# A change to a kernel

A Trainium2 kernel in Tile. Each change is traced through the code before it is run; then its result is given, and at the end why.

## The inputs

From the reference program:

~~~python
kernel_name = 'mk_recurrent_d1_jaxref_r2_9a3359'
_drawn_inputs = setup_inputs
def setup_inputs(seed: int=0):
    np.random.seed(seed)
    _w = jnp.asarray
    def _L0_attn_setup():
        import jax, jax.numpy as jnp
        import numpy as np
        D_MODEL = 512
        N_HEADS = 16
        D_K = D_MODEL // N_HEADS
        WINDOW = 256
        NEG_INF = -1e+30
        key = jax.random.key(seed)
        ks = jax.random.split(key, 9)
        d = D_MODEL
        scale = 0.02
        return {'x': jax.random.normal(ks[0], (1, 1024, d), dtype=jnp.float32), 'Wq': jax.random.normal(ks[1], (d, d), dtype=jnp.float32) * scale, 'bq': jax.random.normal(ks[2], (d,), dtype=jnp.float32) * scale, 'Wk': jax.random.normal(ks[3], (d, d), dtype=jnp.float32) * scale, 'bk': jax.random.normal(ks[4], (d,), dtype=jnp.float32) * scale, 'Wv': jax.random.normal(ks[5], (d, d), dtype=jnp.float32) * scale, 'bv': jax.random.normal(ks[6], (d,), dtype=jnp.float32) * scale, 'Wo': jax.random.normal(ks[7], (d, d), dtype=jnp.float32) * scale, 'bo': jax.random.normal(ks[8], (d,), dtype=jnp.float32) * scale}
    _L0_attn_in = _L0_attn_setup()
    def _L0_ffn_setup():
        import jax, jax.numpy as jnp
        import numpy as np
        MAX_VAL = 100.0
        key = jax.random.key(seed)
        k1, k2, k3 = jax.random.split(key, 3)
        B, S, D_IN, D_OUT = (4, 4096, 512, 512)
        x = jax.random.normal(k1, (B, S, D_IN), dtype=jnp.float32)
        weights = jax.random.normal(k2, (D_OUT, D_IN), dtype=jnp.float32)
        scale = jnp.ones((D_OUT,), dtype=jnp.float32)
        bias = jax.random.normal(k3, (D_OUT,), dtype=jnp.float32)
        return {'x': x, 'weights': weights, 'scale': scale, 'bias': bias}
    _L0_ffn_in = _L0_ffn_setup()
    _d = {'L0_attn_x': _L0_attn_in['x'], 'L0_attn_Wq': _L0_attn_in['Wq'], 'L0_attn_bq': _L0_attn_in['bq'], 'L0_attn_Wk': _L0_attn_in['Wk'], 'L0_attn_bk': _L0_attn_in['bk'], 'L0_attn_Wv': _L0_attn_in['Wv'], 'L0_attn_bv': _L0_attn_in['bv'], 'L0_attn_Wo': _L0_attn_in['Wo'], 'L0_attn_bo': _L0_attn_in['bo'], 'L0_ffn_weights': _L0_ffn_in['weights'], 'L0_ffn_scale': _L0_ffn_in['scale'], 'L0_ffn_bias': _L0_ffn_in['bias']}
    _x0 = _d['L0_attn_x']
    _d['L0_attn_x'] = jax.random.normal(jax.random.fold_in(jax.random.key(seed), 1), (8, 1024, 512), dtype=_x0.dtype)
    del _x0
    return _d
def setup_inputs(seed=0):
    import zlib
    import numpy as np
    out = dict(_drawn_inputs(seed))
    spreads = {'L0_ffn_scale': (1.0, 0.2)}
    factors = {'L0_attn_bq': 22.212, 'L0_attn_bk': 64.0, 'L0_ffn_bias': 3.253}
    for name, (base, spread) in spreads.items():
        noise = np.random.default_rng([zlib.crc32(name.encode()), seed]).standard_normal(out[name].shape)
        drawn = base * np.exp(spread * noise) if base else spread * noise
        out[name] = jnp.asarray(drawn.astype(out[name].dtype))
    for name, factor in factors.items():
        out[name] = (out[name] * factor).astype(out[name].dtype)
    return out
~~~

## The kernel

This version passes the check below.

~~~python
import math
from contextlib import ExitStack
import concourse.bass as bass
import concourse.tile as tile
from concourse import mybir
from concourse.masks import make_causal_mask, make_identity
from concourse._compat import with_exitstack
F32 = mybir.dt.float32
AF = mybir.ActivationFunctionType
ALU = mybir.AluOpType
P = 128
B = 8
L = 1024
D = 512
H = 16
DK = D // H
WINDOW = 256
NT = L // P
NC = D // P
NK = NT // 2
EPS = 1e-5
MAX_VAL = 100.0
MASKED = 1e30
assert WINDOW == 2 * P
@with_exitstack
def tile_gated_window_attention(
    ctx: ExitStack,
    tc: tile.TileContext,
    x: bass.AP,
    wq: bass.AP,
    bq: bass.AP,
    wk: bass.AP,
    bk: bass.AP,
    wv: bass.AP,
    bv: bass.AP,
    wo: bass.AP,
    bo: bass.AP,
    fw: bass.AP,
    fscale: bass.AP,
    fbias: bass.AP,
    out: bass.AP,
):
    nc = tc.nc
    PSUM = bass.MemoryType.PSUM
    const = ctx.enter_context(tc.tile_pool(name="const", bufs=1))
    xpool = ctx.enter_context(tc.tile_pool(name="xpool", bufs=12))
    seq = ctx.enter_context(tc.tile_pool(name="seq", bufs=1))
    heads = ctx.enter_context(tc.tile_pool(name="heads", bufs=2))
    probs = ctx.enter_context(tc.tile_pool(name="probs", bufs=8))
    probsT = ctx.enter_context(tc.tile_pool(name="probsT", bufs=3))
    tmp = ctx.enter_context(tc.tile_pool(name="tmp", bufs=6))
    small = ctx.enter_context(tc.tile_pool(name="small", bufs=6))
    ps_s = ctx.enter_context(tc.tile_pool(name="ps_s", bufs=2, space=PSUM))
    ps_t = ctx.enter_context(tc.tile_pool(name="ps_t", bufs=3, space=PSUM))
    ps_a = ctx.enter_context(tc.tile_pool(name="ps_a", bufs=1, space=PSUM))
    def bank(name):
        return ps_t.tile([P, 512], F32, tag="bank", name=name)
    def temp(name):
        return tmp.tile([P, 512], F32, tag="tmp", name=name)
    copies = [0]
    def evacuate(dst, src):
        copies[0] += 1
        if copies[0] % 2:
            nc.vector.tensor_copy(dst, src)
        else:
            nc.scalar.copy(dst, src)
    xt = {}
    def load_x(b, it):
        t = xpool.tile([P, D], F32, tag="x", name=f"x_{b}_{it}")
        nc.sync.dma_start(t, x[b, it * P : (it + 1) * P, :])
        xt[b, it] = t
    for it in range(4):
        load_x(0, it)
    ident = const.tile([P, P], F32, name="ident")
    make_identity(nc, ident)
    neg_half = const.tile([P, 4], F32, name="neg_half")
    nc.gpsimd.memset(neg_half, -0.5)
    mask = const.tile([P, 2, NK, P], F32, name="mask")
    nc.gpsimd.memset(mask[:, 0], 0.0)
    make_causal_mask(nc, mask[:, 1, 0, :], MASKED)
    for k in range(1, NK):
        nc.gpsimd.tensor_copy(mask[:, 1, k, :], mask[:, 1, 0, :])
    bq_c = const.tile([P, NC], F32, name="bq_c")
    bk_c = const.tile([P, NC], F32, name="bk_c")
    with nc.allow_non_contiguous_dma(reason="two 2 KiB bias vectors, once"):
        nc.scalar.dma_start(bq_c, bq.rearrange("(c p) -> p c", p=P))
        nc.scalar.dma_start(bk_c, bk.rearrange("(c p) -> p c", p=P))
    rows = {}
    for name, src in (("bv", bv), ("bo", bo), ("fscale", fscale), ("fbias", fbias)):
        t = const.tile([P, D], F32, name=f"{name}_r")
        nc.scalar.dma_start(t, src.partition_broadcast(P))
        rows[name] = t
    wT = {}
    def load_weight(name, src):
        stage = []
        for half in range(2):
            t = probs.tile([P, 2, D], F32, tag="p", name=f"{name}_{half}")
            nc.scalar.dma_start(
                t, src[half * 2 * P : (half + 1) * 2 * P, :].rearrange("(o p) d -> p o d", p=P)
            )
            stage.append(t)
        dst = const.tile([P, NC, D], F32, name=f"{name}T")
        for c in range(NC):
            ps = bank(f"{name}T_{c}")
            for o in range(NC):
                nc.tensor.transpose(
                    ps[:, o * P : (o + 1) * P],
                    stage[o // 2][:, o % 2, c * P : (c + 1) * P],
                    ident,
                )
            if name == "fw":
                nc.vector.tensor_scalar(dst[:, c, :], ps, 0.0, 2.0, ALU.is_ge, ALU.mult)
                nc.vector.tensor_scalar(dst[:, c, :], dst[:, c, :], -1.0, None, ALU.add)
            else:
                evacuate(dst[:, c, :], ps)
        wT[name] = dst
    for name, src in (("wv", wv), ("fw", fw), ("wq", wq), ("wk", wk), ("wo", wo)):
        load_weight(name, src)
    xnT = {}
    def layer_norm(b, its):
        if b not in xnT:
            xnT[b] = seq.tile([P, NC, L], F32, tag="xnT", name=f"xnT_{b}")
        n = len(its)
        mv = small.tile([P, 4, 2], F32, tag="mv", name=f"mv_{b}_{its[0]}")
        for i, it in enumerate(its):
            st = small.tile([P, 6], F32, tag="st", name=f"st_{b}_{it}")
            nc.vector.bn_stats(st, xt[b, it])
            nc.vector.bn_aggr(mv[:, i, :], st)
        rstd = small.tile([P, 4], F32, tag="rstd", name=f"rstd_{b}_{its[0]}")
        nc.vector.tensor_scalar(rstd[:, :n], mv[:, :n, 1], EPS, None, ALU.add)
        nc.gpsimd.tensor_tensor(rstd[:, :n], rstd[:, :n], neg_half[:, :n], ALU.pow)
        for i, it in enumerate(its):
            xn = temp(f"xn_{b}_{it}")
            nc.vector.tensor_scalar(
                xn, xt[b, it], mv[:, i, 0:1], rstd[:, i : i + 1], ALU.subtract, ALU.mult
            )
            ps = bank(f"xnT_ps_{b}_{it}")
            for c in range(NC):
                nc.tensor.transpose(
                    ps[:, c * P : (c + 1) * P], xn[:, c * P : (c + 1) * P], ident
                )
            evacuate(
                xnT[b][:, :, it * P : (it + 1) * P],
                ps.rearrange("p (c t) -> p c t", c=NC),
            )
    vt, gt, qt, kt = {}, {}, {}, {}
    def project_tokens(ps, b, it, w):
        for c in range(NC):
            nc.tensor.matmul(
                ps,
                lhsT=xnT[b][:, c, it * P : (it + 1) * P],
                rhs=w[:, c, :],
                start=(c == 0),
                stop=(c == NC - 1),
            )
    def values(b):
        v = seq.tile([P, NT, D], F32, tag="v", name=f"v_{b}")
        for it in range(NT):
            ps = bank(f"v_ps_{b}_{it}")
            project_tokens(ps, b, it, wT["wv"])
            nc.vector.tensor_tensor(v[:, it, :], ps, rows["bv"], ALU.add)
        vt[b] = v
    def gates(b):
        g = seq.tile([P, NT, D], F32, tag="g", name=f"g_{b}")
        for it in range(NT):
            ps = bank(f"y_ps_{b}_{it}")
            project_tokens(ps, b, it, wT["fw"])
            y = temp(f"y_{b}_{it}")
            nc.vector.tensor_tensor(y, ps, rows["fscale"], ALU.mult)
            nc.gpsimd.tensor_tensor(y, y, rows["fbias"], ALU.add)
            nc.vector.tensor_scalar(y, y, MAX_VAL, -MAX_VAL, ALU.min, ALU.max)
            e = temp(f"e_{b}_{it}")
            nc.vector.scalar_tensor_tensor(e, y, -1.0, y, ALU.mult, ALU.min)
            nc.scalar.activation(e, e, AF.Exp)
            nc.vector.scalar_tensor_tensor(g[:, it, :], y, 0.0, e, ALU.is_ge, ALU.max)
            nc.vector.tensor_scalar(e, e, 1.0, None, ALU.add)
            nc.vector.reciprocal(e, e)
            nc.gpsimd.tensor_tensor(e, y, e, ALU.mult)
            nc.gpsimd.tensor_tensor(g[:, it, :], g[:, it, :], e, ALU.mult)
        gt[b] = g
    def queries_keys(b, g):
        q = heads.tile([P, L], F32, tag="qa", name=f"q_{b}_{g}", bufs=5)
        k = heads.tile([P, L], F32, tag="k", name=f"k_{b}_{g}")
        for dst, w, bias in ((q, wT["wq"], bq_c), (k, wT["wk"], bk_c)):
            for half in range(2):
                cols = slice(half * 512, (half + 1) * 512)
                ps = bank(f"qk_ps_{b}_{g}_{half}")
                for c in range(NC):
                    nc.tensor.matmul(
                        ps,
                        lhsT=w[:, c, g * P : (g + 1) * P],
                        rhs=xnT[b][:, c, cols],
                        start=(c == 0),
                        stop=(c == NC - 1),
                    )
                if dst is q:
                    nc.vector.tensor_scalar(
                        q[:, cols], ps, bias[:, g : g + 1], -1.0 / math.sqrt(DK),
                        ALU.add, ALU.mult,
                    )
                else:
                    nc.scalar.activation(
                        k[:, cols], ps, AF.Identity, bias=bias[:, g : g + 1], scale=1.0
                    )
        qt[b, g] = q
        kt[b, g] = k.rearrange("p (t two j) -> p two t j", two=2, j=P)
    aT = {}
    class Group:
        def __init__(self, b, g, c):
            self.b, self.g, self.c = b, g, c
            self.njt = NK * (1 + c)
            self.sums = small.tile([P, NK, 4], F32, tag="sums", name=f"sums_{b}_{g}_{c}")
            self.av = None
    def scores(grp, pt, h, k):
        b, g, c, njt = grp.b, grp.g, grp.c, grp.njt
        it = 2 * k + c
        hs = slice(h * DK, (h + 1) * DK)
        ps = ps_s.tile([P, 2, 512], F32, tag="s", name=f"s_{b}_{g}_{c}_{h}_{k}")
        for par in range(1 + c):
            nc.tensor.matmul(
                ps[:, par, :],
                lhsT=qt[b, g][hs, it * P : (it + 1) * P],
                rhs=kt[b, g][hs, par, :, :],
                start=True,
                stop=True,
            )
        low = small.tile([P, 1], F32, tag="low", name=f"low_{b}_{g}_{c}_{h}_{k}")
        n = njt * P
        nc.vector.tensor_tensor_reduce(
            out=pt[:, :n],
            in0=ps.rearrange("p a j -> p (a j)")[:, :n],
            in1=mask.rearrange("p a t j -> p (a t j)")[:, 2 * NK * P - n :],
            scale=1.0,
            scalar=3.0e38,
            op0=ALU.add,
            op1=ALU.min,
            accum_out=low,
        )
        nc.scalar.activation(
            pt[:, :n], pt[:, :n], AF.Exp, bias=low, scale=-1.0,
            accum_out=grp.sums[:, k, h : h + 1],
        )
    def transpose_probs(unit, slot):
        grp, hp, kp, pts = unit
        ps = bank(f"pT_ps_{grp.b}_{grp.g}_{grp.c}_{hp}_{kp}_{slot}")
        for hh in range(2):
            for kk in range(2):
                o = (hh * 2 + kk) * P
                nc.tensor.transpose(
                    ps[:, o : o + P], pts[hh, kk][:, slot * P : (slot + 1) * P], ident
                )
        pT = probsT.tile([P, 512], F32, tag="pT", name=f"pT_{grp.b}_{grp.g}_{grp.c}_{hp}_{kp}_{slot}")
        evacuate(pT, ps)
        return pT
    def attend(unit, slot, pT):
        grp, hp, kp, _ = unit
        b, g, c = grp.b, grp.g, grp.c
        if grp.av is None:
            grp.av = ps_a.tile([P, 512], F32, tag="av", name=f"av_{b}_{g}_{c}")
        jt = 2 * (slot % NK) + slot // NK
        for hh in range(2):
            h = 2 * hp + hh
            nc.tensor.matmul(
                grp.av[h * DK : (h + 1) * DK, kp * 256 : (kp + 1) * 256],
                lhsT=vt[b][:, jt, g * P + h * DK : g * P + (h + 1) * DK],
                rhs=pT[:, hh * 256 : (hh + 1) * 256],
                start=(slot == 0),
                stop=(slot == grp.njt - 1),
            )
    def normalise(grp):
        b, g, c = grp.b, grp.g, grp.c
        if (b, g) not in aT:
            aT[b, g] = heads.tile([P, L], F32, tag="qa", name=f"aT_{b}_{g}", bufs=5)
        r = temp(f"r_{b}_{g}_{c}")
        nc.vector.reciprocal(
            r.rearrange("p (n d) -> p n d", d=DK),
            grp.sums.rearrange("p k h -> p (k h)").unsqueeze(2).to_broadcast([P, NK * 4, DK]),
        )
        ps = bank(f"rT_ps_{b}_{g}_{c}")
        for k in range(NK):
            nc.tensor.transpose(ps[:, k * P : (k + 1) * P], r[:, k * P : (k + 1) * P], ident)
        rT = temp(f"rT_{b}_{g}_{c}")
        nc.scalar.copy(rT, ps)
        nc.vector.tensor_tensor(aT[b, g][:, c * 512 : (c + 1) * 512], grp.av, rT, ALU.mult)
    pending = []
    ready = []
    def drain_ready():
        while ready:
            unit, slot, pT, last = ready.pop(0)
            attend(unit, slot, pT)
            if last:
                normalise(unit[0])
    def drain_pending(count):
        for _ in range(min(count, len(pending))):
            unit, slot, last = pending.pop(0)
            ready.append((unit, slot, transpose_probs(unit, slot), last))
    def attention(b, g, c):
        grp = Group(b, g, c)
        for hp in range(2):
            for kp in range(2):
                pts = {}
                per_step = -(-len(pending) // 4)
                for kk in range(2):
                    for hh in range(2):
                        pt = probs.tile(
                            [P, L], F32, tag="p", name=f"p_{b}_{g}_{c}_{hp}_{kp}_{hh}_{kk}"
                        )
                        pts[hh, kk] = pt
                        scores(grp, pt, 2 * hp + hh, 2 * kp + kk)
                        drain_ready()
                        drain_pending(per_step)
                unit = (grp, hp, kp, pts)
                end = hp == 1 and kp == 1
                for slot in range(grp.njt):
                    pending.append((unit, slot, end and slot == grp.njt - 1))
    def flush():
        while pending or ready:
            drain_pending(2)
            drain_ready()
    def output(b, it):
        ps = bank(f"o_ps_{b}_{it}")
        col = (it % 2) * 512 + (it // 2) * P
        for g in range(NC):
            nc.tensor.matmul(
                ps,
                lhsT=aT[b, g][:, col : col + P],
                rhs=wT["wo"][:, g, :],
                start=(g == 0),
                stop=(g == NC - 1),
            )
        s = temp(f"s_{b}_{it}")
        nc.vector.tensor_tensor(s, ps, rows["bo"], ALU.add)
        nc.gpsimd.tensor_tensor(s, s, gt[b][:, it, :], ALU.mult)
        nc.gpsimd.tensor_tensor(s, s, xt[b, it], ALU.add)
        nc.sync.dma_start(out[b, it * P : (it + 1) * P, :], s)
    for it in range(4, NT):
        load_x(0, it)
    layer_norm(0, [0, 1, 2, 3])
    layer_norm(0, [4, 5, 6, 7])
    for b in range(B):
        more = b + 1 < B
        if more:
            for it in range(4):
                load_x(b + 1, it)
        values(b)
        gates(b)
        queries_keys(b, 0)
        for g in range(NC):
            attention(b, g, 0)
            if g + 1 < NC:
                queries_keys(b, g + 1)
            elif more:
                layer_norm(b + 1, [0, 1, 2, 3])
            attention(b, g, 1)
        flush()
        for it in range(NT):
            output(b, it)
            if more and it < 4:
                load_x(b + 1, 4 + it)
        if more:
            layer_norm(b + 1, [4, 5, 6, 7])
_INS = [
    "L0_attn_x",
    "L0_attn_Wq",
    "L0_attn_bq",
    "L0_attn_Wk",
    "L0_attn_bk",
    "L0_attn_Wv",
    "L0_attn_bv",
    "L0_attn_Wo",
    "L0_attn_bo",
    "L0_ffn_weights",
    "L0_ffn_scale",
    "L0_ffn_bias",
]
_OUTS = [((B, L, D), "float32")]
def kernel(**inputs):
    import numpy as _np
    import concourse.bacc as _bacc
    import concourse.tile as _tile
    from concourse import mybir as _mybir
    from concourse.bass_utils import run_bass_kernel_spmd as _run
    nc = _bacc.Bacc("TRN2", target_bir_lowering=False, num_devices=1)
    arrays, args = {}, []
    for name in _INS:
        a = _np.ascontiguousarray(inputs[name])
        arrays[f"in_{name}_dram"] = a
        args.append(
            nc.dram_tensor(
                f"in_{name}_dram", a.shape, _mybir.dt.from_np(a.dtype), kind="ExternalInput"
            ).ap()
        )
    for i, (shape, dtype) in enumerate(_OUTS):
        dt = _mybir.dt.from_np(_np.dtype(dtype))
        args.append(nc.dram_tensor(f"out_{i}_dram", shape, dt, kind="ExternalOutput").ap())
    with _tile.TileContext(nc) as tc:
        tile_gated_window_attention(tc, *args)
    r = _run(nc, [arrays], core_ids=[0])
    got = tuple(r.results[0][f"out_{i}_dram"] for i in range(len(_OUTS)))
    return got[0]
~~~

## The check

Each version is built for the chip and then run in the instruction-level simulator with its race detector on. The run must end, and the outputs must be finite and agree with the reference within bounds. A version can fail by a data race, a semaphore race, a deadlock, NaN or inf, wrong values, a read of memory that it has not written, or a refusal by the build. The simulator fills memory that was never written with NaN and refuses most reads of bytes that still belong to an earlier tile. Tile gives a tile its slot at its first write; tiles of one tag take their slots in the order in which the code first writes them, while other ready work may be reordered; a deadlock over slots is found when the kernel is built.

## Change 1, to the kernel above

~~~diff
--- before.py
+++ after.py
@@ -3,11 +3,13 @@
 import concourse.bass as bass
 import concourse.tile as tile
 from concourse import mybir
-from concourse.masks import make_causal_mask, make_identity
+from concourse.masks import make_identity
 from concourse._compat import with_exitstack
 F32 = mybir.dt.float32
+BF16 = mybir.dt.bfloat16
 AF = mybir.ActivationFunctionType
 ALU = mybir.AluOpType
+AX = mybir.AxisListType
 P = 128
 B = 8
 L = 1024
@@ -17,11 +19,29 @@
 WINDOW = 256
 NT = L // P
 NC = D // P
-NK = NT // 2
+NH = P // DK
+HALF = 512
 EPS = 1e-5
 MAX_VAL = 100.0
-MASKED = 1e30
-assert WINDOW == 2 * P
+MASKED = -1e30
+LOWEST = -3.0e38
+SCALE = 1.0 / math.sqrt(DK)
+NW = L // WINDOW
+MT = P // NW
+assert MT == 32 and DK == 32 and NW == 4
+S_QUADS = [
+    [(4, 0, 512)],
+    [(5, 0, 512)],
+    [(6, 0, 512)],
+    [(7, 0, 512)],
+    [(7, 512, 1024)],
+    [(4, 512, 640), (6, 512, 896)],
+    [(5, 512, 768), (1, 0, 256)],
+    [(3, 0, 512)],
+    [(0, 0, 128), (2, 0, 384)],
+]
+T_QUADS = [(1, [0]), (1, [1]), (1, [2]), (1, [3]), (1, [4]), (1, [5, 7]), (1, [6]),
+           (0, [0]), (0, [1, 3]), (0, [2])]
 @with_exitstack
 def tile_gated_window_attention(
     ctx: ExitStack,
@@ -42,21 +62,75 @@
 ):
     nc = tc.nc
     PSUM = bass.MemoryType.PSUM
-    const = ctx.enter_context(tc.tile_pool(name="const", bufs=1))
-    xpool = ctx.enter_context(tc.tile_pool(name="xpool", bufs=12))
-    seq = ctx.enter_context(tc.tile_pool(name="seq", bufs=1))
-    heads = ctx.enter_context(tc.tile_pool(name="heads", bufs=2))
-    probs = ctx.enter_context(tc.tile_pool(name="probs", bufs=8))
-    probsT = ctx.enter_context(tc.tile_pool(name="probsT", bufs=3))
-    tmp = ctx.enter_context(tc.tile_pool(name="tmp", bufs=6))
-    small = ctx.enter_context(tc.tile_pool(name="small", bufs=6))
-    ps_s = ctx.enter_context(tc.tile_pool(name="ps_s", bufs=2, space=PSUM))
-    ps_t = ctx.enter_context(tc.tile_pool(name="ps_t", bufs=3, space=PSUM))
-    ps_a = ctx.enter_context(tc.tile_pool(name="ps_a", bufs=1, space=PSUM))
-    def bank(name):
-        return ps_t.tile([P, 512], F32, tag="bank", name=name)
+    def pool(name, bufs, **kw):
+        return ctx.enter_context(tc.tile_pool(name=name, bufs=bufs, **kw))
+    const = pool("const", 1)
+    xpool = pool("xpool", 4)
+    xres = pool("xres", 2)
+    seq = pool("seq", 2)
+    vpool = pool("vpool", 16)
+    qk = pool("qk", 3)
+    heads = pool("heads", 5)
+    probs = pool("probs", 2)
+    tmp = pool("tmp", 4)
+    parts = pool("parts", 2)
+    rows_p = pool("rows", 2)
+    small = pool("small", 4)
+    spill = pool("spill", 2, space=bass.MemoryType.DRAM)
+    ps_q = pool("ps_q", 1, space=PSUM)
+    ps_a = pool("ps_a", 1, space=PSUM)
+    ps_t = pool("ps_t", 2, space=PSUM)
+    def bank(name, dtype=F32, n=512):
+        return ps_t.tile([P, n], dtype, tag="bank", name=name)
     def temp(name):
-        return tmp.tile([P, 512], F32, tag="tmp", name=name)
+        return tmp.tile([P, D], F32, tag="tmp", name=name)
+    def tokens(a, b, it):
+        return a[b].rearrange("(w m) d -> m w d", w=NW)[it * MT : (it + 1) * MT]
+    xt = {}
+    def load_x(b, it):
+        t = xpool.tile([P, D], F32, tag="x", name=f"x_{b}_{it}")
+        nc.sync.dma_start(t, tokens(x, b, it))
+        xt[b, it] = t
+    for it in range(4):
+        load_x(0, it)
+    ident = const.tile([P, P], F32, name="ident")
+    make_identity(nc, ident)
+    identb = const.tile([P, P], BF16, name="identb")
+    nc.vector.tensor_copy(identb, ident)
+    neg_half = const.tile([P, 4], F32, name="neg_half")
+    nc.gpsimd.memset(neg_half, -0.5)
+    ones = const.tile([P, DK], F32, name="ones")
+    nc.gpsimd.memset(ones, 1.0)
+    neg1 = const.tile([P, P], BF16, name="neg1")
+    nc.gpsimd.memset(neg1, -1.0)
+    after = const.tile([P, P], BF16, name="after")
+    place_of = const.tile([P, P], BF16, name="place_of")
+    stage = const.tile([P, P], F32, name="stage")
+    nc.gpsimd.memset(after, 0.0)
+    nc.gpsimd.memset(stage, 0.0)
+    for h in range(NH):
+        nc.vector.tensor_copy(
+            stage[h * MT : (h + 1) * MT, :].rearrange("r (m w) -> r m w", w=NW),
+            ident[h * MT : (h + 1) * MT, h * MT : (h + 1) * MT].unsqueeze(2).to_broadcast([MT, MT, NW]),
+        )
+        rows = after[h * MT : (h + 1) * MT, :].rearrange("r (m w) -> r m w", w=NW)
+        nc.gpsimd.affine_select(
+            out=rows, in_=rows, compare_op=ALU.is_ge, fill=MASKED, base=0,
+            pattern=[[-1, MT], [0, NW]], channel_multiplier=1,
+        )
+    nc.vector.tensor_copy(place_of, stage)
+    bq_c = const.tile([P, NC], F32, name="bq_c")
+    bk_c = const.tile([P, NC], F32, name="bk_c")
+    bv_c = const.tile([P, NC], F32, name="bv_c")
+    with nc.allow_non_contiguous_dma(reason="three 2 KiB bias vectors, once"):
+        for t, src in ((bq_c, bq), (bk_c, bk), (bv_c, bv)):
+            nc.scalar.dma_start(t, src.rearrange("(c p) -> p c", p=P))
+    rows = {}
+    for name, src in (("bo", bo), ("fscale", fscale), ("fbias", fbias)):
+        t = const.tile([P, D], F32, name=f"{name}_r")
+        nc.scalar.dma_start(t, src.partition_broadcast(P))
+        rows[name] = t
+    wT = {}
     copies = [0]
     def evacuate(dst, src):
         copies[0] += 1
@@ -64,62 +138,31 @@
             nc.vector.tensor_copy(dst, src)
         else:
             nc.scalar.copy(dst, src)
-    xt = {}
-    def load_x(b, it):
-        t = xpool.tile([P, D], F32, tag="x", name=f"x_{b}_{it}")
-        nc.sync.dma_start(t, x[b, it * P : (it + 1) * P, :])
-        xt[b, it] = t
-    for it in range(4):
-        load_x(0, it)
-    ident = const.tile([P, P], F32, name="ident")
-    make_identity(nc, ident)
-    neg_half = const.tile([P, 4], F32, name="neg_half")
-    nc.gpsimd.memset(neg_half, -0.5)
-    mask = const.tile([P, 2, NK, P], F32, name="mask")
-    nc.gpsimd.memset(mask[:, 0], 0.0)
-    make_causal_mask(nc, mask[:, 1, 0, :], MASKED)
-    for k in range(1, NK):
-        nc.gpsimd.tensor_copy(mask[:, 1, k, :], mask[:, 1, 0, :])
-    bq_c = const.tile([P, NC], F32, name="bq_c")
-    bk_c = const.tile([P, NC], F32, name="bk_c")
-    with nc.allow_non_contiguous_dma(reason="two 2 KiB bias vectors, once"):
-        nc.scalar.dma_start(bq_c, bq.rearrange("(c p) -> p c", p=P))
-        nc.scalar.dma_start(bk_c, bk.rearrange("(c p) -> p c", p=P))
-    rows = {}
-    for name, src in (("bv", bv), ("bo", bo), ("fscale", fscale), ("fbias", fbias)):
-        t = const.tile([P, D], F32, name=f"{name}_r")
-        nc.scalar.dma_start(t, src.partition_broadcast(P))
-        rows[name] = t
-    wT = {}
     def load_weight(name, src):
-        stage = []
+        st = probs.tile([P, NC, D], F32, tag="p", name=f"{name}_st")
         for half in range(2):
-            t = probs.tile([P, 2, D], F32, tag="p", name=f"{name}_{half}")
             nc.scalar.dma_start(
-                t, src[half * 2 * P : (half + 1) * 2 * P, :].rearrange("(o p) d -> p o d", p=P)
-            )
-            stage.append(t)
-        dst = const.tile([P, NC, D], F32, name=f"{name}T")
+                st[:, half * 2 : half * 2 + 2, :],
+                src[half * 2 * P : (half + 1) * 2 * P, :].rearrange("(o p) d -> p o d", p=P),
+            )
+        dst = const.tile([P, NC, D], BF16 if name == "fw" else F32, name=f"{name}T")
         for c in range(NC):
             ps = bank(f"{name}T_{c}")
             for o in range(NC):
                 nc.tensor.transpose(
-                    ps[:, o * P : (o + 1) * P],
-                    stage[o // 2][:, o % 2, c * P : (c + 1) * P],
-                    ident,
+                    ps[:, o * P : (o + 1) * P], st[:, o, c * P : (c + 1) * P], ident
                 )
             if name == "fw":
-                nc.vector.tensor_scalar(dst[:, c, :], ps, 0.0, 2.0, ALU.is_ge, ALU.mult)
-                nc.vector.tensor_scalar(dst[:, c, :], dst[:, c, :], -1.0, None, ALU.add)
+                sg = temp(f"sign_{c}")
+                nc.vector.tensor_scalar(sg, ps, 0.0, 2.0, ALU.is_ge, ALU.mult)
+                nc.vector.tensor_scalar(dst[:, c, :], sg, -1.0, None, ALU.add)
+            elif name == "wo":
+                nc.vector.tensor_scalar(dst[:, c, :], ps, 0.5, None, ALU.mult)
             else:
                 evacuate(dst[:, c, :], ps)
         wT[name] = dst
-    for name, src in (("wv", wv), ("fw", fw), ("wq", wq), ("wk", wk), ("wo", wo)):
-        load_weight(name, src)
     xnT = {}
     def layer_norm(b, its):
-        if b not in xnT:
-            xnT[b] = seq.tile([P, NC, L], F32, tag="xnT", name=f"xnT_{b}")
         n = len(its)
         mv = small.tile([P, 4, 2], F32, tag="mv", name=f"mv_{b}_{its[0]}")
         for i, it in enumerate(its):
@@ -130,235 +173,349 @@
         nc.vector.tensor_scalar(rstd[:, :n], mv[:, :n, 1], EPS, None, ALU.add)
         nc.gpsimd.tensor_tensor(rstd[:, :n], rstd[:, :n], neg_half[:, :n], ALU.pow)
         for i, it in enumerate(its):
+            half = it // 4
+            if (b, half) not in xnT:
+                xnT[b, half] = seq.tile([P, NC, HALF], F32, tag="xnT", name=f"xnT_{b}_{half}")
             xn = temp(f"xn_{b}_{it}")
             nc.vector.tensor_scalar(
-                xn, xt[b, it], mv[:, i, 0:1], rstd[:, i : i + 1], ALU.subtract, ALU.mult
+                xn, xt.pop((b, it)), mv[:, i, 0:1], rstd[:, i : i + 1], ALU.subtract, ALU.mult
             )
             ps = bank(f"xnT_ps_{b}_{it}")
             for c in range(NC):
                 nc.tensor.transpose(
                     ps[:, c * P : (c + 1) * P], xn[:, c * P : (c + 1) * P], ident
                 )
-            evacuate(
-                xnT[b][:, :, it * P : (it + 1) * P],
+            nc.scalar.copy(
+                xnT[b, half][:, :, (it % 4) * P : (it % 4 + 1) * P],
                 ps.rearrange("p (c t) -> p c t", c=NC),
             )
-    vt, gt, qt, kt = {}, {}, {}, {}
-    def project_tokens(ps, b, it, w):
+    def xn_cols(b, it):
+        return xnT[b, it // 4][:, :, (it % 4) * P : (it % 4 + 1) * P]
+    vt, qt, kt, gd = {}, {}, {}, {}
+    def values(b, it):
+        ps = bank(f"v_ps_{b}_{it}")
+        xc = xn_cols(b, it)
         for c in range(NC):
             nc.tensor.matmul(
-                ps,
-                lhsT=xnT[b][:, c, it * P : (it + 1) * P],
-                rhs=w[:, c, :],
-                start=(c == 0),
-                stop=(c == NC - 1),
-            )
-    def values(b):
-        v = seq.tile([P, NT, D], F32, tag="v", name=f"v_{b}")
-        for it in range(NT):
-            ps = bank(f"v_ps_{b}_{it}")
-            project_tokens(ps, b, it, wT["wv"])
-            nc.vector.tensor_tensor(v[:, it, :], ps, rows["bv"], ALU.add)
-        vt[b] = v
-    def gates(b):
-        g = seq.tile([P, NT, D], F32, tag="g", name=f"g_{b}")
-        for it in range(NT):
-            ps = bank(f"y_ps_{b}_{it}")
-            project_tokens(ps, b, it, wT["fw"])
-            y = temp(f"y_{b}_{it}")
-            nc.vector.tensor_tensor(y, ps, rows["fscale"], ALU.mult)
-            nc.gpsimd.tensor_tensor(y, y, rows["fbias"], ALU.add)
-            nc.vector.tensor_scalar(y, y, MAX_VAL, -MAX_VAL, ALU.min, ALU.max)
-            e = temp(f"e_{b}_{it}")
-            nc.vector.scalar_tensor_tensor(e, y, -1.0, y, ALU.mult, ALU.min)
-            nc.scalar.activation(e, e, AF.Exp)
-            nc.vector.scalar_tensor_tensor(g[:, it, :], y, 0.0, e, ALU.is_ge, ALU.max)
-            nc.vector.tensor_scalar(e, e, 1.0, None, ALU.add)
-            nc.vector.reciprocal(e, e)
-            nc.gpsimd.tensor_tensor(e, y, e, ALU.mult)
-            nc.gpsimd.tensor_tensor(g[:, it, :], g[:, it, :], e, ALU.mult)
-        gt[b] = g
-    def queries_keys(b, g):
-        q = heads.tile([P, L], F32, tag="qa", name=f"q_{b}_{g}", bufs=5)
-        k = heads.tile([P, L], F32, tag="k", name=f"k_{b}_{g}")
-        for dst, w, bias in ((q, wT["wq"], bq_c), (k, wT["wk"], bk_c)):
-            for half in range(2):
-                cols = slice(half * 512, (half + 1) * 512)
-                ps = bank(f"qk_ps_{b}_{g}_{half}")
-                for c in range(NC):
+                ps, lhsT=xc[:, c, :], rhs=wT["wv"][:, c, :], start=(c == 0), stop=(c == NC - 1)
+            )
+        vt[b, it] = vpool.tile([P, D], F32, tag="v", name=f"v_{b}_{it}")
+        nc.scalar.copy(vt[b, it], ps)
+    def queries_keys(b, g, half):
+        if (b, g) not in qt:
+            qt[b, g] = qk.tile([P, L], F32, tag="q", name=f"q_{b}_{g}")
+            kt[b, g] = qk.tile([P, L], F32, tag="k", name=f"k_{b}_{g}")
+        for dst, w, bias in ((qt[b, g], wT["wq"], bq_c), (kt[b, g], wT["wk"], bk_c)):
+            ps = bank(f"qk_ps_{b}_{g}_{half}")
+            for c in range(NC):
+                nc.tensor.matmul(
+                    ps,
+                    lhsT=w[:, c, g * P : (g + 1) * P],
+                    rhs=xnT[b, half][:, c, :],
+                    start=(c == 0),
+                    stop=(c == NC - 1),
+                )
+            nc.scalar.activation(
+                dst[:, half * HALF : (half + 1) * HALF], ps, AF.Identity,
+                bias=bias[:, g : g + 1], scale=1.0,
+            )
+    def gate(b, it):
+        xc = xn_cols(b, it)
+        x1 = parts.tile([P, NC, P], BF16, tag="x1", name=f"x1_{b}_{it}")
+        x2 = parts.tile([P, NC, P], BF16, tag="x2", name=f"x2_{b}_{it}")
+        x3 = parts.tile([P, NC, P], BF16, tag="x3", name=f"x3_{b}_{it}")
+        rest = parts.tile([P, NC, P], F32, tag="rest", name=f"rest_{b}_{it}", bufs=1)
+        nc.vector.tensor_copy(x1, xc)
+        nc.gpsimd.tensor_tensor(rest, xc, x1, ALU.subtract)
+        nc.vector.tensor_copy(x2, rest)
+        nc.gpsimd.tensor_tensor(x3, rest, x2, ALU.subtract)
+        ps = bank(f"y_ps_{b}_{it}")
+        for i, part in enumerate((x1, x2, x3)):
+            for c in range(NC):
+                nc.tensor.matmul(
+                    ps, lhsT=part[:, c, :], rhs=wT["fw"][:, c, :],
+                    start=(i == 0 and c == 0), stop=(i == 2 and c == NC - 1),
+                )
+        y = temp(f"y_{b}_{it}")
+        nc.vector.tensor_tensor(y, ps, rows["fscale"], ALU.mult)
+        nc.gpsimd.tensor_tensor(y, y, rows["fbias"], ALU.add)
+        nc.vector.tensor_scalar(y, y, MAX_VAL, -MAX_VAL, ALU.min, ALU.max)
+        t = temp(f"t_{b}_{it}")
+        nc.scalar.activation(t, y, AF.Tanh, scale=0.5)
+        nc.vector.scalar_tensor_tensor(t, t, 1.0, y, ALU.add, ALU.mult)
+        if b not in gd:
+            gd[b] = spill.tile([NT, P, D], F32, tag="g", name=f"g_{b}")
+        nc.sync.dma_start(gd[b][it], t)
+    mt_sets = []
+    for s in range(2):
+        t = const.tile([P, NT, P], BF16, name=f"mt_{s}")
+        nc.gpsimd.memset(t, 0.0)
+        pm = const.tile([P, 2, NT, NH], F32, name=f"pm_{s}")
+        nc.gpsimd.memset(pm, LOWEST)
+        mt_sets.append((t, pm))
+    shift = {}
+    def quad(name):
+        return ps_q.tile([P, NH, 512], F32, tag="quad", name=name)
+    def head_rows(h):
+        return slice(h * DK, (h + 1) * DK)
+    def maxima_quad(b, g, n):
+        sc = quad(f"s_{b}_{g}_{n}")
+        _, pm = mt_sets[g % 2]
+        at = 0
+        for i, lo, hi in S_QUADS[n]:
+            own = lo <= i * P < hi
+            w = hi - lo
+            for h in range(NH):
+                nc.tensor.matmul(
+                    sc[:, h, at : at + w],
+                    lhsT=qt[b, g][head_rows(h), i * P : (i + 1) * P],
+                    rhs=kt[b, g][head_rows(h), lo:hi],
+                    start=(at == 0),
+                    stop=not own,
+                    skip_group_check=True,
+                )
+            if own:
+                for h in range(NH):
                     nc.tensor.matmul(
-                        ps,
-                        lhsT=w[:, c, g * P : (g + 1) * P],
-                        rhs=xnT[b][:, c, cols],
-                        start=(c == 0),
-                        stop=(c == NC - 1),
+                        sc[:, h, at + w - P : at + w],
+                        lhsT=place_of[head_rows(h), :],
+                        rhs=after[head_rows(h), :],
+                        start=False,
+                        stop=True,
+                        skip_group_check=True,
                     )
-                if dst is q:
-                    nc.vector.tensor_scalar(
-                        q[:, cols], ps, bias[:, g : g + 1], -1.0 / math.sqrt(DK),
-                        ALU.add, ALU.mult,
+            at += w
+        at = 0
+        for i, lo, hi in S_QUADS[n]:
+            w = hi - lo
+            nc.vector.tensor_reduce(
+                pm[:, 0 if lo == 0 else 1, i, :], sc[:, :, at : at + w], AX.X, ALU.max
+            )
+            at += w
+    def shift_rows(b, g, half):
+        mt, pm = mt_sets[g % 2]
+        its = slice(half * 4, half * 4 + 4)
+        m = small.tile([P, 4, NH], F32, tag="m", name=f"m_{b}_{g}_{half}")
+        nc.vector.tensor_tensor(m, pm[:, 0, its, :], pm[:, 1, its, :], ALU.max)
+        piece = mt.rearrange("p i (h r) -> p i h r", h=NH)[:, its]
+        nc.vector.tensor_copy(piece[:, :, :, 0], m)
+        nc.vector.tensor_tensor(m, m, piece[:, :, :, 0], ALU.subtract)
+        nc.vector.tensor_copy(piece[:, :, :, 1], m)
+        nc.vector.tensor_tensor(piece[:, :, :, 2], m, piece[:, :, :, 1], ALU.subtract)
+        ps = bank(f"mT_ps_{b}_{g}_{half}", BF16)
+        for i in range(4):
+            nc.tensor.transpose(ps[:, i * P : (i + 1) * P], mt[:, half * 4 + i, :], identb)
+        t = rows_p.tile([P, HALF], BF16, tag=f"shift{half}", name=f"shift_{b}_{g}_{half}")
+        nc.scalar.copy(t, ps)
+        shift[b, g, half] = t
+    def segments(n):
+        f, tiles = T_QUADS[n]
+        at, segs = 0, []
+        for j in tiles:
+            lo = max(j * P - f * HALF, 0)
+            segs.append((j, lo, HALF - lo, at))
+            at += HALF - lo
+        return f, segs, at
+    def probs_quad(b, g, n):
+        f, segs, total = segments(n)
+        sc = quad(f"t_{b}_{g}_{n}")
+        for k, (j, lo, w, at) in enumerate(segs):
+            q0 = f * HALF + lo
+            for h in range(NH):
+                nc.tensor.matmul(
+                    sc[:, h, at : at + w],
+                    lhsT=kt[b, g][head_rows(h), j * P : (j + 1) * P],
+                    rhs=qt[b, g][head_rows(h), q0 : q0 + w],
+                    start=(k == 0),
+                    stop=False,
+                    skip_group_check=True,
+                )
+        for j, lo, w, at in segs:
+            if j * P >= f * HALF:
+                for h in range(NH):
+                    nc.tensor.matmul(
+                        sc[:, h, at : at + P],
+                        lhsT=after[head_rows(h), :],
+                        rhs=place_of[head_rows(h), :],
+                        start=False,
+                        stop=False,
+                        skip_group_check=True,
                     )
-                else:
-                    nc.scalar.activation(
-                        k[:, cols], ps, AF.Identity, bias=bias[:, g : g + 1], scale=1.0
+            for h in range(NH):
+                r = slice(h * DK, h * DK + 3)
+                nc.tensor.matmul(
+                    sc[:, h, at : at + w],
+                    lhsT=neg1[r, :],
+                    rhs=shift[b, g, f][r, lo : lo + w],
+                    start=False,
+                    stop=True,
+                    skip_group_check=True,
+                )
+        pt = probs.tile([P, NH, 512], F32, tag="p", name=f"p_{b}_{g}_{n}")
+        nc.scalar.activation(pt[:, :, :total], sc[:, :, :total], AF.Exp, scale=SCALE)
+        return pt
+    acc = {}
+    aT = {}
+    def attend_quad(b, g, n, pt):
+        f, segs, _ = segments(n)
+        first = n == 0 or T_QUADS[n - 1][0] != f
+        last = n == len(T_QUADS) - 1 or T_QUADS[n + 1][0] != f
+        if first:
+            acc[b, g, f] = (
+                ps_a.tile([P, HALF], F32, tag="av", name=f"av_{b}_{g}_{f}"),
+                ps_a.tile([P, HALF], F32, tag="sum", name=f"sum_{b}_{g}_{f}"),
+            )
+        av, sums = acc[b, g, f]
+        for k, (j, lo, w, at) in enumerate(segs):
+            for dst, of in ((av, vt[b, j]), (sums, None)):
+                for h in range(NH):
+                    nc.tensor.matmul(
+                        dst[head_rows(h), lo : lo + w],
+                        lhsT=ones if of is None else of[:, g * P + h * DK : g * P + (h + 1) * DK],
+                        rhs=pt[:, h, at : at + w],
+                        start=(first and k == 0),
+                        stop=(last and k == len(segs) - 1),
+                        skip_group_check=True,
                     )
-        qt[b, g] = q
-        kt[b, g] = k.rearrange("p (t two j) -> p two t j", two=2, j=P)
-    aT = {}
-    class Group:
-        def __init__(self, b, g, c):
-            self.b, self.g, self.c = b, g, c
-            self.njt = NK * (1 + c)
-            self.sums = small.tile([P, NK, 4], F32, tag="sums", name=f"sums_{b}_{g}_{c}")
-            self.av = None
-    def scores(grp, pt, h, k):
-        b, g, c, njt = grp.b, grp.g, grp.c, grp.njt
-        it = 2 * k + c
-        hs = slice(h * DK, (h + 1) * DK)
-        ps = ps_s.tile([P, 2, 512], F32, tag="s", name=f"s_{b}_{g}_{c}_{h}_{k}")
-        for par in range(1 + c):
-            nc.tensor.matmul(
-                ps[:, par, :],
-                lhsT=qt[b, g][hs, it * P : (it + 1) * P],
-                rhs=kt[b, g][hs, par, :, :],
-                start=True,
-                stop=True,
-            )
-        low = small.tile([P, 1], F32, tag="low", name=f"low_{b}_{g}_{c}_{h}_{k}")
-        n = njt * P
-        nc.vector.tensor_tensor_reduce(
-            out=pt[:, :n],
-            in0=ps.rearrange("p a j -> p (a j)")[:, :n],
-            in1=mask.rearrange("p a t j -> p (a t j)")[:, 2 * NK * P - n :],
-            scale=1.0,
-            scalar=3.0e38,
-            op0=ALU.add,
-            op1=ALU.min,
-            accum_out=low,
-        )
-        nc.scalar.activation(
-            pt[:, :n], pt[:, :n], AF.Exp, bias=low, scale=-1.0,
-            accum_out=grp.sums[:, k, h : h + 1],
-        )
-    def transpose_probs(unit, slot):
-        grp, hp, kp, pts = unit
-        ps = bank(f"pT_ps_{grp.b}_{grp.g}_{grp.c}_{hp}_{kp}_{slot}")
-        for hh in range(2):
-            for kk in range(2):
-                o = (hh * 2 + kk) * P
-                nc.tensor.transpose(
-                    ps[:, o : o + P], pts[hh, kk][:, slot * P : (slot + 1) * P], ident
-                )
-        pT = probsT.tile([P, 512], F32, tag="pT", name=f"pT_{grp.b}_{grp.g}_{grp.c}_{hp}_{kp}_{slot}")
-        evacuate(pT, ps)
-        return pT
-    def attend(unit, slot, pT):
-        grp, hp, kp, _ = unit
-        b, g, c = grp.b, grp.g, grp.c
-        if grp.av is None:
-            grp.av = ps_a.tile([P, 512], F32, tag="av", name=f"av_{b}_{g}_{c}")
-        jt = 2 * (slot % NK) + slot // NK
-        for hh in range(2):
-            h = 2 * hp + hh
-            nc.tensor.matmul(
-                grp.av[h * DK : (h + 1) * DK, kp * 256 : (kp + 1) * 256],
-                lhsT=vt[b][:, jt, g * P + h * DK : g * P + (h + 1) * DK],
-                rhs=pT[:, hh * 256 : (hh + 1) * 256],
-                start=(slot == 0),
-                stop=(slot == grp.njt - 1),
-            )
-    def normalise(grp):
-        b, g, c = grp.b, grp.g, grp.c
-        if (b, g) not in aT:
-            aT[b, g] = heads.tile([P, L], F32, tag="qa", name=f"aT_{b}_{g}", bufs=5)
-        r = temp(f"r_{b}_{g}_{c}")
-        nc.vector.reciprocal(
-            r.rearrange("p (n d) -> p n d", d=DK),
-            grp.sums.rearrange("p k h -> p (k h)").unsqueeze(2).to_broadcast([P, NK * 4, DK]),
-        )
-        ps = bank(f"rT_ps_{b}_{g}_{c}")
-        for k in range(NK):
-            nc.tensor.transpose(ps[:, k * P : (k + 1) * P], r[:, k * P : (k + 1) * P], ident)
-        rT = temp(f"rT_{b}_{g}_{c}")
-        nc.scalar.copy(rT, ps)
-        nc.vector.tensor_tensor(aT[b, g][:, c * 512 : (c + 1) * 512], grp.av, rT, ALU.mult)
-    pending = []
-    ready = []
-    def drain_ready():
-        while ready:
-            unit, slot, pT, last = ready.pop(0)
-            attend(unit, slot, pT)
-            if last:
-                normalise(unit[0])
-    def drain_pending(count):
-        for _ in range(min(count, len(pending))):
-            unit, slot, last = pending.pop(0)
-            ready.append((unit, slot, transpose_probs(unit, slot), last))
-    def attention(b, g, c):
-        grp = Group(b, g, c)
-        for hp in range(2):
-            for kp in range(2):
-                pts = {}
-                per_step = -(-len(pending) // 4)
-                for kk in range(2):
-                    for hh in range(2):
-                        pt = probs.tile(
-                            [P, L], F32, tag="p", name=f"p_{b}_{g}_{c}_{hp}_{kp}_{hh}_{kk}"
-                        )
-                        pts[hh, kk] = pt
-                        scores(grp, pt, 2 * hp + hh, 2 * kp + kk)
-                        drain_ready()
-                        drain_pending(per_step)
-                unit = (grp, hp, kp, pts)
-                end = hp == 1 and kp == 1
-                for slot in range(grp.njt):
-                    pending.append((unit, slot, end and slot == grp.njt - 1))
-    def flush():
-        while pending or ready:
-            drain_pending(2)
-            drain_ready()
+        if last:
+            aT[b, g, f] = heads.tile([P, HALF], F32, tag=f"a{f}", name=f"aT_{b}_{g}_{f}")
+            r = temp(f"r_{b}_{g}_{f}")
+            for s in range(2):
+                cols = slice(s * 256, (s + 1) * 256)
+                nc.vector.reciprocal(r[:, cols], sums[:, cols])
+            nc.vector.tensor_tensor(aT[b, g, f], av, r, ALU.mult)
+    back = {}
+    order = [(b, it) for b in range(B + 1) for it in (4, 5, 6, 7, 0, 1, 2, 3)]
+    def fetch_back(b, it):
+        g = xres.tile([P, D], F32, tag="gb", name=f"gb_{b}_{it}")
+        nc.sync.dma_start(g, gd[b][it])
+        xr = xres.tile([P, D], F32, tag="xb", name=f"xb_{b}_{it}")
+        nc.sync.dma_start(xr, tokens(x, b, it))
+        back[b, it] = g, xr
     def output(b, it):
+        if (b, it) not in back:
+            fetch_back(b, it)
+        ahead = order[order.index((b, it)) + 1]
+        if ahead not in back and ahead[0] == b:
+            fetch_back(*ahead)
         ps = bank(f"o_ps_{b}_{it}")
-        col = (it % 2) * 512 + (it // 2) * P
         for g in range(NC):
             nc.tensor.matmul(
                 ps,
-                lhsT=aT[b, g][:, col : col + P],
+                lhsT=aT[b, g, it // 4][:, (it % 4) * P : (it % 4 + 1) * P],
                 rhs=wT["wo"][:, g, :],
                 start=(g == 0),
                 stop=(g == NC - 1),
             )
+        gb, xr = back.pop((b, it))
         s = temp(f"s_{b}_{it}")
         nc.vector.tensor_tensor(s, ps, rows["bo"], ALU.add)
-        nc.gpsimd.tensor_tensor(s, s, gt[b][:, it, :], ALU.mult)
-        nc.gpsimd.tensor_tensor(s, s, xt[b, it], ALU.add)
-        nc.sync.dma_start(out[b, it * P : (it + 1) * P, :], s)
+        nc.gpsimd.tensor_tensor(s, s, gb, ALU.mult)
+        nc.gpsimd.tensor_tensor(s, s, xr, ALU.add)
+        nc.sync.dma_start(tokens(out, b, it), s)
+    def beside(b, g):
+        more = b + 1 < B
+        def vs(first, n):
+            return [lambda it=it: values(b + 1, it) for it in range(first, first + n)]
+        def qks(bb, gg):
+            return [lambda half=half: queries_keys(bb, gg, half) for half in range(2)]
+        def norm(half):
+            def run():
+                layer_norm(b + 1, list(range(4 * half, 4 * half + 4)))
+                if half == 0:
+                    for it in range(4, NT):
+                        load_x(b + 1, it)
+            return [run]
+        todo = []
+        if more:
+            gts = range(g * 4, g * 4 + 4) if g < 2 else ()
+        else:
+            gts = range(g * 2, g * 2 + 2)
+        gts = [lambda it=it: gate(b, it) for it in gts]
+        if g < 2:
+            q0, q1 = qks(b, g + 2)
+            outs = []
+            if b > 0:
+                first = 4 * (1 - g)
+                outs = [(lambda it=it: output(b - 1, it)) for it in range(first, first + 4)]
+            todo += [q0] + outs[:2] + gts[:2] + [q1] + outs[2:] + gts[2:]
+        elif more:
+            if g == 2:
+                q0, q1 = qks(b + 1, 0)
+                v = vs(0, 4)
+                todo += norm(0) + [q0] + v[:2] + norm(1) + [q1] + v[2:]
+            else:
+                todo += qks(b + 1, 1) + vs(4, 4)
+        else:
+            todo += gts
+        return todo
+    load_weight("wq", wq)
+    layer_norm(0, [0, 1, 2, 3])
     for it in range(4, NT):
         load_x(0, it)
-    layer_norm(0, [0, 1, 2, 3])
+    load_weight("wk", wk)
     layer_norm(0, [4, 5, 6, 7])
+    for half in range(2):
+        queries_keys(0, 0, half)
+    load_weight("wv", wv)
+    for n in range(len(S_QUADS)):
+        maxima_quad(0, 0, n)
+        if n == 0:
+            for it in range(NT):
+                values(0, it)
+        if n == 3:
+            for half in range(2):
+                queries_keys(0, 1, half)
+            load_weight("fw", fw)
+        if n == 6:
+            shift_rows(0, 0, 1)
+            load_weight("wo", wo)
+    shift_rows(0, 0, 0)
+    bvb = probs.tile([P, NC, P], F32, tag="p", name="bvb")
+    nc.vector.tensor_copy(bvb, bv_c.unsqueeze(2).to_broadcast([P, NC, P]))
+    ps = bank("bo_ps")
+    for c in range(NC):
+        nc.tensor.matmul(
+            ps, lhsT=bvb[:, c, :], rhs=wT["wo"][:, c, :], start=(c == 0), stop=(c == NC - 1)
+        )
+    nc.vector.scalar_tensor_tensor(rows["bo"], rows["bo"], 0.5, ps, ALU.mult, ALU.add)
+    NQ = len(T_QUADS)
+    held = None
     for b in range(B):
-        more = b + 1 < B
-        if more:
-            for it in range(4):
-                load_x(b + 1, it)
-        values(b)
-        gates(b)
-        queries_keys(b, 0)
         for g in range(NC):
-            attention(b, g, 0)
-            if g + 1 < NC:
-                queries_keys(b, g + 1)
-            elif more:
-                layer_norm(b + 1, [0, 1, 2, 3])
-            attention(b, g, 1)
-        flush()
-        for it in range(NT):
-            output(b, it)
-            if more and it < 4:
-                load_x(b + 1, 4 + it)
-        if more:
-            layer_norm(b + 1, [4, 5, 6, 7])
+            nxt = (b, g + 1) if g + 1 < NC else (b + 1, 0)
+            if nxt[0] >= B:
+                nxt = None
+            if g == 1 and b + 1 < B:
+                for it in range(4):
+                    load_x(b + 1, it)
+            todo = beside(b, g)
+            done, slots = 0, 2 * NQ
+            def fill(k):
+                nonlocal done
+                while done < len(todo) and done * slots < (k + 1) * len(todo):
+                    todo[done]()
+                    done += 1
+            for n in range(NQ):
+                pt = probs_quad(b, g, n)
+                if held is not None:
+                    attend_quad(*held)
+                held = (b, g, n, pt)
+                fill(2 * n)
+                if nxt is not None and n < len(S_QUADS):
+                    maxima_quad(*nxt, n)
+                    if n == 6:
+                        shift_rows(*nxt, 1)
+                    if n == 8:
+                        shift_rows(*nxt, 0)
+                fill(2 * n + 1)
+                if (b, g) == (B - 1, NC - 1) and n >= 7:
+                    output(b, n - 3)
+                    if n == NQ - 1:
+                        output(b, 7)
+    attend_quad(*held)
+    for it in range(4):
+        output(B - 1, it)
 _INS = [
     "L0_attn_x",
     "L0_attn_Wq",
~~~

### Trace

1. The hunks in order.
- Imports and constants: `BF16`, `AX`, `MASKED = -1e30`, `S_QUADS`, `T_QUADS`.
- Pools: `ps_q`, `ps_a`, `ps_t` in PSUM, a DRAM `spill` pool, and smaller x buffers.
- `tokens` permutes the rows of x and out.
- New masks `after` and `place_of`; `bv_c` replaces the bv row.
- `load_weight`: bf16 `fw`, halved `wo`.
- `xnT` is kept in halves; values carry no bias.
- `gate` uses three bf16 parts and Tanh, then spills.
- `maxima_quad`, `shift_rows`, `probs_quad` and `attend_quad` replace the probability transposes.
- Output fetches gate and x again.
- The main loop is pipelined through `beside` and `fill`.

2. Does the token permutation preserve the mask? The old c=0 queries see parity-0 keys under a causal block. The c=1 queries see parity 0 freely and parity 1 causally. So a key is allowed when its place in its window is at most the query's, whatever the window. With `"(w m) d -> m w d"`, tile `it` holds m in [32it, 32it+32) and partition 4m'+w. Key tiles j<i are free, j=i is masked by m, and j>i is excluded. The output uses the same `tokens`. The DMA pairs [128,512] with [32,4,512], both 65536 elements in one order, and the SBUF side steps partitions only in dim 0. Whether the builder accepts the differing ranks cannot be read here; this stays a residual risk.

3. Is the mask right? `affine_select` keeps r-m >= 0, so `after[r, m]` is -1e30 for m>r. `place_of[r, q]` is 1 where q's m is r. The S product gives `after[m_q, k]`, and the T product with operands swapped gives the same at [k, q]. `stage` and `after` are memset before use. Each copy starts at 0, 32, 64 or 96 on both operands. -1e30 fits bf16, and each column of `place_of` has a single 1 per head.

4. Do the S quads cover everything? Row 4 is 0-512 and 512-640; row 5 is 0-512 and 512-768; row 6 ends at 896, row 7 at 1024. Rows 0 to 3 are 128, 256, 384 and 512 wide. Shared quads add to 128+384, 256+256 and 128+384, so none exceeds 512. For (4,0,512), `own` asks 512<512 and is false. For (3,0,512) the mask lands at 384, the diagonal. `pm[:, 1]` for rows 0 to 3 stays -3e38, which the maximum ignores.

5. Written bits in the quad: head h owns bank h. `start=(at == 0)` clears that bank on all quadrants. The second segment with start False meets clear bits and overwrites; the mask then adds on set bits. The T side uses `start=(k == 0)` likewise: quad 5 puts tile 5 at 0-384 and tile 7 at 384-512. Could two row tiles share a bank, which the Trainium skill's PSUM page warns about? Every write into `sc[:, h]` reads rows of head h, including `r = slice(h * DK, h * DK + 3)`. No two do.

6. `attend_quad`: four column tiles write disjoint quadrants of `av`, each with K=128. The first segment (j=0, lo=0, w=512) clears and writes every column in each quadrant, at n=0 and n=7. Later segments add at j=5 128-512, j=7 384-512, j=6 256-512. `ones` gives the sum on all 32 rows of its head, so `av * r` aligns. The product has one PSUM input, the reciprocal another alone.

7. The shift: `m` is split into three bf16 pieces at columns 32h+0..2 of `mt`, whose other bytes are memset. The bf16 transpose writes aligned even runs of 128, and rows 32h..32h+2 hold the pieces. `neg1` subtracts their sum. Exp then scales by 1/sqrt(32), as the scale has left q. The maximum lies within the unmasked set, so no sum is zero and masked entries give 0.

8. Biases and gate: softmax weights sum to one, so bv adds Wo·bv. `bo_ps` is that times the halved `wo`, and `bo` is multiplied by 0.5. The gate is (tanh(y/2)+1)·y = 2·silu(y), which cancels the half. x1+x2+x3 carries about 24 bits and the signs are exact. For y near -100 the result is near zero within rounding.

9. Space. Const is about 49920 bytes. The others are 8192 xpool, 8192 xres, 16384 seq, 32768 vpool, 24576 qk, 20480 heads, 16384 probs, 8192 tmp, 8192 parts, 4096 rows and about 640 small. The total is about 198000, under about 208 KiB. PSUM is 4+2+2 = 8 banks.

10. Slots, first trips. `pt` n=2 needs pt 0 free, and `attend_quad(*held)` for n=0 is written at n=1. The quad has one buffer: probs writes, Exp reads, maxima writes, the reduces read. `av` for f=0 is first written at n=8 (held n=7), after the f=1 division written at n=7.

11. A middle trip, b=3. q slots: g=0 adds (3,2) beside (3,0),(3,1). g=1 adds (3,3) once (3,0) is finished; g=2 adds (4,0) in place of (3,1). `maxima_quad` for (4,0) runs in g=3, and both halves come from g=2. `xnT[4,0]` replaces `xnT[3,0]` in g=2; its last readers, gates and q/k of groups 2 and 3, were all written in g=0 and g=1. `values(4, it)` takes the slots of batch 2, whose last attend is at the top of (3,0).

12. `heads`, five per tag: a1 of (3,0) is the fifth. (3,1) needs (2,0), read by outputs 4-7 written in (3,0). a0 of (3,0) appears at the top of (3,1), and a0 of (3,1) at the top of (3,2), after outputs 0-3. Does output 4 of batch 2 precede aT[2,3,1]? No: that was written at n=7 of (2,3). `fill(19)` empties every list. x slots: `norm(0)` finishes tiles 0-3 before loading 4-7.

13. Spill and the end. Gates for batch 3 finish in g=1 and are read in (4,0) and (4,1). Batch 7 gates are two per group; gate 7 falls at k=10 of (7,3), before output 4 at n=7. `fetch_back` holds the current and next pair, matching two buffers. After (7,3), `order` still has (8,4), which is skipped by the batch test. Attend n=9 precedes outputs 0-3. Spill tiles come from a pool, so the write-to-read order is tracked.

14. Shift timing: `shift_rows(*nxt, 1)` at n=6 needs quads 0-6, which hold all rows 4-7, and half 0 follows n=8. Two slots per tag hold current and next. `pm` and `mt` alternate by g%2, with overlaps ordered by tile dependencies.

15. Weighing: no fault was met. The riskiest new access is the accumulation of several segments in one PSUM bank, closed by `start=(k == 0)` with disjoint columns and one row tile per bank. What remains is builder acceptance of the permuted DMA; the partly stopped groups are covered by `skip_group_check=True`. The forecast is a pass.

Verdict before the run: it passes the check (chance of passing: 82 in 100).

### Result

The version passed the check. It also gave the right result on a Trainium2 chip.

## Why change 1 passed

A near version deadlocked:

~~~text
DeadlockException: Deadlock detected!
Tile aT_7_1_16789 (needed by I-16793, InstTensorTensor from kernel.py::387) is waiting for a slot of tag 'a' of pool 'heads' (bufs=5); all of that tag's slots are held by aT_6_0_14131, aT_6_1_14731, aT_6_2_15326, aT_6_3_15781, aT_7_0_16283.
Tile av_7_1_0_16831 (needed by I-16833, InstMatmult from kernel.py::372) is waiting for a slot of tag 'av' of pool 'ps_a' (bufs=1); all of that tag's slots are held by av_7_1_1_16468.
Tile p_7_2_0_16933 (needed by I-16934, InstActivation from kernel.py::355) is waiting for a slot of tag 'p' of pool 'probs' (bufs=3); all of that tag's slots are held by p_7_1_7_16779, p_7_1_8_16829, p_7_1_9_16898.
[cut]
~~~

From that version to this one (the hunks that bear on the fault; 2 others are left out):

~~~diff
--- before.py
+++ after.py
@@ -379,12 +379,12 @@
                     )
         if last:
-            if (b, g) not in aT:
-                aT[b, g] = heads.tile([P, L], F32, tag="a", name=f"aT_{b}_{g}")
+            aT[b, g, f] = heads.tile([P, HALF], F32, tag=f"a{f}", name=f"aT_{b}_{g}_{f}")
             r = temp(f"r_{b}_{g}_{f}")
             for s in range(2):
                 cols = slice(s * 256, (s + 1) * 256)
                 nc.vector.reciprocal(r[:, cols], sums[:, cols])
-            nc.vector.tensor_tensor(aT[b, g][:, f * HALF : (f + 1) * HALF], av, r, ALU.mult)
+            nc.vector.tensor_tensor(aT[b, g, f], av, r, ALU.mult)
     back = {}
+    order = [(b, it) for b in range(B + 1) for it in (4, 5, 6, 7, 0, 1, 2, 3)]
     def fetch_back(b, it):
         g = xres.tile([P, D], F32, tag="gb", name=f"gb_{b}_{it}")
@@ -394,9 +394,14 @@
         back[b, it] = g, xr
     def output(b, it):
+        if (b, it) not in back:
+            fetch_back(b, it)
+        ahead = order[order.index((b, it)) + 1]
+        if ahead not in back and ahead[0] == b:
+            fetch_back(*ahead)
         ps = bank(f"o_ps_{b}_{it}")
         for g in range(NC):
             nc.tensor.matmul(
                 ps,
-                lhsT=aT[b, g][:, it * P : (it + 1) * P],
+                lhsT=aT[b, g, it // 4][:, (it % 4) * P : (it % 4 + 1) * P],
                 rhs=wT["wo"][:, g, :],
                 start=(g == 0),
@@ -410,44 +415,38 @@
         nc.sync.dma_start(tokens(out, b, it), s)
     def beside(b, g):
+        more = b + 1 < B
+        def vs(first, n):
+            return [lambda it=it: values(b + 1, it) for it in range(first, first + n)]
+        def qks(bb, gg):
+            return [lambda half=half: queries_keys(bb, gg, half) for half in range(2)]
+        def norm(half):
+            def run():
+                layer_norm(b + 1, list(range(4 * half, 4 * half + 4)))
+                if half == 0:
+                    for it in range(4, NT):
+                        load_x(b + 1, it)
+            return [run]
         todo = []
-        more = b + 1 < B
-        def outputs(first, count):
-            for it in range(first, first + count):
-                todo.append(lambda it=it: output(b - 1, it))
-        def gates(first, count):
-            for it in range(first, first + count):
-                todo.append(lambda it=it: gate(b, it))
-        def projections(bb, gg):
-            for half in range(2):
-                todo.append(lambda half=half: queries_keys(bb, gg, half))
-        if b > 0:
-            n = 4 if more else 2
-            first = g * n
-            if first < NT:
-                for it in range(first, first + n):
-                    fetch_back(b - 1, it) if it < first + 2 else None
-                for k in range(n):
-                    it = first + k
-                    def one(it=it, k=k):
-                        output(b - 1, it)
-                        if k + 2 < n:
-                            fetch_back(b - 1, it + 2)
-                    todo.append(one)
+        if more:
+            gts = range(g * 4, g * 4 + 4) if g < 2 else ()
+        else:
+            gts = range(g * 2, g * 2 + 2)
+        gts = [lambda it=it: gate(b, it) for it in gts]
         if g < 2:
-            gates(g * 4, 4) if more else gates(g * 2, 2)
-            projections(b, g + 2)
+            q0, q1 = qks(b, g + 2)
+            outs = []
+            if b > 0:
+                first = 4 * (1 - g)
+                outs = [(lambda it=it: output(b - 1, it)) for it in range(first, first + 4)]
+            todo += [q0] + outs[:2] + gts[:2] + [q1] + outs[2:] + gts[2:]
+        elif more:
+            if g == 2:
+                q0, q1 = qks(b + 1, 0)
+                v = vs(0, 4)
+                todo += norm(0) + [q0] + v[:2] + norm(1) + [q1] + v[2:]
+            else:
+                todo += qks(b + 1, 1) + vs(4, 4)
         else:
-            if not more:
-                gates(g * 2, 2)
-            else:
-                if g == 2:
-                    for s in range(2):
-                        its = [4 * s, 4 * s + 1, 4 * s + 2, 4 * s + 3]
-                        todo.append(lambda its=its: (layer_norm(b + 1, its), [load_x(b + 1, i) for i in range(4, 8) if its[0] == 0]))
-                projections(b + 1, g - 2)
-                for it in range((g - 2) * 4, (g - 2) * 4 + 4):
-                    todo.append(lambda it=it: values(b + 1, it))
-                if g == 1:
-                    pass
+            todo += gts
         return todo
     load_weight("wq", wq)
~~~

The easiest place to break was the slots of `heads` (bufs=5). By the Tile rule, a tile takes its slot at its first write and frees it only after its last use, here its last reader. Four tiles of the previous batch plus the first of the new one fill a tag.

In the near version one `[P, L]` tile of tag `a` served both halves. With `more` false, `n = 4 if more else 2` and `first = g * n` spread batch 6's outputs over all four groups of batch 7. Output 7, a reader of `aT_6_0` to `aT_6_3`, was written in (7,3), yet `aT_7_1` is first written in (7,1). The message lists exactly those four and `aT_7_0` as holders. `av_7_1_1` stays held behind the blocked multiply, which blocks `av_7_1_0` and then the `p` tile.

Here `first = 4 * (1 - g)` has no `more` term, so batch 7 behaves like the others: outputs 4-7 in g=0 and 0-3 in g=1. Tag `a1` of (7,1) is written at n=7 of (7,1), after outputs 4-7. Tag `a0` of (7,1) is written at the top of (7,2), after outputs 0-3. The split by `tag=f"a{f}"` bears on the order too: in (7,1) outputs 2 and 3 fall at k=15 and k=17, after the n=7 write, for which a full-width tile would need a slot (not run).

The trace in hindsight. The forecast was right. Step 12 decided it: it counted five tiles per tag and set outputs 4-7 and 0-3 before the writes that need their slots. It walked batch 3 only; batch 7, where the near version failed, has `outs` independent of `more`, so the same count holds. Step 15 ranked PSUM accumulation as the riskiest access, though the near failure lay in the slots. The recounted space comes to 198,016 bytes, the PSUM to 8 banks, and gate 7 to k=10. The run settles the doubts of steps 2 and 15: the builder accepts the permuted DMA, and the partly stopped groups pass the check. The first had rested on unseen builder behaviour.

To carry over. When output work of one batch is deferred into the next, count for every batch, the last with its own branch included, whether the last reader of each old tile is written before the first write that needs its slot.
